# A change to a kernel

A Trainium2 kernel in raw Bass. Each change is traced through the code before it is run; then its result is given, and at the end why.

## The inputs

From the reference program:

~~~python
kernel_name = 'mk_lm_tower_d2_tok_ids256_r4_55a10f'
~~~

The reference program's inputs, by name, type and shape:

~~~text
x: int32 [8, 1024]
L0_tok_emb1: float32 [128, 64]
L0_tok_emb2: float32 [128, 64]
L0_tok_W: float32 [64, 128]
L0_tok_b: float32 [64]
L0_ffn_W1: float32 [64, 256]
L0_ffn_b1: float32 [256]
L0_ffn_Wg: float32 [256, 8]
L0_ffn_bg: float32 [8]
L0_ffn_Wd: float32 [8, 256, 64]
L0_ffn_bd: float32 [8, 64]
L1_attn_w1: float32 [128, 64]
L1_attn_b1: float32 [128]
L1_attn_wd: float32 [128, 1, 5]
L1_attn_bd: float32 [128]
L1_attn_gamma: float32 [128]
L1_attn_beta: float32 [128]
L1_attn_rmean: float32 [128]
L1_attn_rvar: float32 [128]
L1_attn_A: float32 [128]
L1_attn_Bm: float32 [128, 8]
L1_attn_Cm: float32 [128, 8]
L1_attn_Dv: float32 [128]
L1_attn_w2: float32 [64, 128]
L1_attn_b2: float32 [64]
L1_ffn_Wr: float32 [64, 64]
L1_ffn_br: float32 [64]
L1_ffn_W1: float32 [64, 64, 128]
L1_ffn_b1: float32 [64, 128]
L1_ffn_W2: float32 [64, 128, 64]
L1_ffn_b2: float32 [64, 64]
~~~

## The kernel

This version passes the check below. Parts that the changes do not touch are left out, as marked.

~~~python
from contextlib import ExitStack
import concourse.bass as bass
from concourse import mybir
ALU = mybir.AluOpType
ACT = mybir.ActivationFunctionType
AX = mybir.AxisListType.X
F32 = mybir.dt.float32
BF16 = mybir.dt.bfloat16
F16 = mybir.dt.float16
I32 = mybir.dt.int32
U32 = mybir.dt.uint32
P = 128
D = 64
SEQS, SEQ = 8, 1024
T = SEQ // P
HALVES = 2
TH = SEQS * T // HALVES
VOCAB = 128
HID = 256
CH = HID // P
E8 = 8
TAPS = 5
STATE = 8
EX = 64
HID2 = 128
TOP = 2
LN_EPS = 1e-5
BN_EPS = 1e-5
BLOCKS = TH * P * TOP // P + EX
GROUP = 4
GROUPS = BLOCKS // GROUP
IN_RANGE = "an expert is a count of 1 to 64 first blocks at or before a block, less one"
RING = 4
SLOTS = BLOCKS * P
W65 = D + 1
PARTS = 3
EX_BITS = 6
STAGE_E = 16
RSQRT_SEED = 0x5F3759DF
RSQRT_FIT = (1.87634855, -1.25160037, 0.37525265)
def lm_tower(nc, a, out):
    ctx = ExitStack()
    with ctx:
        def sb(name, shape, dt=F32):
            return ctx.enter_context(nc.sbuf_tensor(name, shape, dt))
        def sem(name):
            return ctx.enter_context(nc.semaphore(name))
        idx_dram = nc.dram_tensor("idx_dram", [2, SEQS * SEQ], BF16)
        xs_dram = [nc.dram_tensor(f"xs_dram{h}", [SLOTS, 2 * D], F16) for h in range(HALVES)]
        ys_dram = [nc.dram_tensor(f"ys_dram{h}", [SLOTS, D], F32) for h in range(HALVES)]
        table_parts = sb("table_parts", [VOCAB, 3, 2, D], BF16)
        ffn_w1 = sb("ffn_w1", [P, PARTS, HID], BF16)
        ffn_b1 = sb("ffn_b1", [P, CH])
        ffn_wg = sb("ffn_wg", [P, CH, E8])
# ... lines 55 to 66 left out
        moe_br = sb("moe_br", [P, EX])
        moe_w1 = sb("moe_w1", [P, PARTS, EX, HID2], BF16)
        moe_b1 = sb("moe_b1", [HID2, EX])
        moe_w2 = sb("moe_w2", [HID2, EX, D])
        ident = sb("ident", [P, P])
        ident16 = sb("ident16", [P, P], F16)
        before = sb("before", [P, P], BF16)
        ones = sb("ones", [P, P], BF16)
        iota_p = sb("iota_p", [P, 1])
        iota_e = sb("iota_e", [P, EX])
# ... lines 77 to 115 left out
        def early(rows_, cols, dt=F32):
            v = gst[0:rows_, used[0] // (EX * (TH + 1) // 2), used[0] % (EX * (TH + 1) // 2):][:, 0:cols]
            used[0] += cols
            return v if dt == F32 else v.bitcast(dt)
# ... lines 120 to 156 left out
        wide = [ctx.enter_context(nc.psum_tensor(f"wide{i}", [P, 512], F32)) for i in range(4)]
        trp = [ctx.enter_context(nc.psum_tensor(f"trp{i}", [P, 512], F32)) for i in range(2)]
        outp = [ctx.enter_context(nc.psum_tensor(f"outp{i}", [P, 512], F32)) for i in range(2)]
# ... lines 160 to 180 left out
        LN = ("attention", "experts8", "ssm", "router")
# ... lines 182 to 205 left out
        w1_loaded, w1_split, b2_loaded, split_step = sem("w1_loaded"), sem("w1_split"), sem("b2_loaded"), sem("split_step")
        out_ready, out_stored = sem("out_ready"), sem("out_stored")
        N_TOK_LOADS, N_SETUP_LOADS = 4, 23
        TURNED = (3, 2, 2, 2)
        SJ = 2 * T
        LAST = SEQS - 1
        HALF = T // 2
        def row(v):
            return v.rearrange("(a n) -> a n", a=1)
        def bcast_rows(v, n):
            return row(v).to_broadcast([n, v.shape[0]])
        class Group:
            def __init__(self, i, n):
                self.i, self.n = i, n
            def __add__(self, k):
                return self.n + k if self.i is None else 2 * self.i + (self.n + k)
            def count(self, per, k):
                return self.n * per + k if self.i is None else self.i * (2 * per) + (self.n * per + k)
            def of_parity(self):
                return self.n // 2 + 1 if self.i is None else self.i + (self.n // 2 + 1)
            def tiles(self):
                return slice(self.n * T, (self.n + 1) * T) if self.i is None else bass.ds(self.i * (2 * T) + self.n * T, T)
            def before(self):
                return Group(self.i, self.n - 1)
            def after(self):
                return Group(self.i, self.n + 1)
        def parity(g):
            return g.n % 2
        def turn_bank(k):
            return k % 2
        BATCH = 4
        ZEROS = SLOTS * D // P // (TH * D)
        class Batch:
            def __init__(self, i, n):
                self.i, self.n = i, n
            def __add__(self, k):
                return self.n + k if self.i is None else RING * self.i + (self.n + k)
            def place(self):
                return self.n % RING
            def landed(self, half):
                turns = half * GROUPS // RING + self.n // RING + 1
                return 16 * turns if self.i is None else 16 * self.i + 16 * turns
            def at(self, per=1):
                return (slice(self.n * per, (self.n + 1) * per) if self.i is None else
                        bass.ds(self.i * (RING * per) + self.n * per, per))
        def experts(eng, half, g, groups=1):
            return nc.values_load_multi_w_load_instructions(
                expert[half][0:1, g.at(GROUP) if groups == 1 else slice(g.n * GROUP, (g.n + groups) * GROUP)],
                engines=[eng.engine], min_val=0, max_val=EX - 1, skip_runtime_bounds_check_because=IN_RANGE)[1]
# ... lines 255 to 269 left out
        def alone(eng):
            eng.sem_inc(waits_passed, 1)
        block = ctx.enter_context(nc.Block())
        @block.sync
        def _(sp):
# ... lines 275 to 280 left out
            def load_idx(n):
                sp.dma_start(idx_row[:, :, n % 2 * SEQ:(n % 2 + 1) * SEQ],
                             idx_dram[:, n * SEQ:(n + 1) * SEQ].rearrange("(a k) n -> a k n", a=1).to_broadcast([P, 2, SEQ])
                             ).then_inc(idx_loaded[n % 2], 16)
            def next_idx(n):
                sp.wait_ge(hot_ready, n - 1)
                load_idx(n)
# ... lines 288 to 329 left out
            for half in range(HALVES):
# ... lines 331 to 335 left out
                def load(g):
                    sp.dma_start(xbt[:, g.place(), :], src[g.at()].rearrange("a r d -> (a r) d"),
                                 transpose=True).then_inc(xbt_loaded[g.place()], 16)
                def refill(g):
                    sp.wait_ge(hb_mm, g + (half * GROUPS + 1 - RING))
                    load(g)
                def store(g):
                    sp.wait_ge(yb_ready, g + (half * GROUPS + 3))
                    sp.dma_start(dst[g.at()].rearrange("a p n -> p (a n)"),
                                 yb[:, g.place(), :, :].rearrange("p j d -> p (j d)")).then_inc(yb_stored[g.place()], 16)
# ... lines 346 to 364 left out
        def _(pool):
            pool.memset(ident[:, :], 0.0).then_inc(consts, 1)
            pool.memset(before[:, :], 1.0).then_inc(consts, 1)
            pool.memset(ones[:, :], 1.0).then_inc(consts, 1)
            pool.wait_ge(consts, 3)
            pool.affine_select(out=ident[:, :], in_=ident[:, :], compare_op=ALU.not_equal, fill=1.0,
# ... lines 371 to 373 left out
            pool.iota(iota_p[:, :], [[0, 1]], base=0, channel_multiplier=1,
                      allow_small_or_imprecise_dtypes=True).then_inc(consts, 1)
            pool.iota(iota_e[:, :], [[1, EX]], base=0, channel_multiplier=0,
                      allow_small_or_imprecise_dtypes=True).then_inc(consts, 1)
            pool.iota(rank_e8[:, :], [[-1, E8]], base=E8, channel_multiplier=0,
                      allow_small_or_imprecise_dtypes=True).then_inc(consts, 1)
            pool.wait_ge(consts, 8)
            pool.tensor_copy(ident16[:, :], ident[:, :]).then_inc(consts, 1)
# ... lines 382 to 387 left out
            for c in range(EX // STAGE_E):
                pool.wait_ge(w1_loaded, 32 * (c + 1))
                for part in range(PARTS):
                    dst = moe_w1[:, part, c * STAGE_E:(c + 1) * STAGE_E, :].rearrange("p e n -> p (e n)")
                    pool.tensor_copy(dst, moe_w1f).then_inc(split_step, 1)
                    at += 1
# ... lines 394 to 423 left out
        def _(act):
# ... lines 425 to 436 left out
            def evacuate(q, stage):
                s = parity(q)
                for k in range(TURNED[stage]):
                    act.wait_ge(tr_ready[stage], q.count(TURNED[stage], k + 1))
                    if stage == 0:
                        dst, src = (xt, xt_high, xt_low)[k][s][:, :], trp[turn_bank(k)][:, :].bitcast(F16)
                    else:
                        dst, src = xt[s][:, k * 512:(k + 1) * 512], trp[turn_bank(k)][:, :].bitcast(F16)[:, 0:512]
                    act.activation(dst, src, ACT.Copy).then_inc(xt_ready[stage], 1)
            def tanh(q):
                s = parity(q)
                act.wait_ge(tok_mm, q + 1)
                act.activation(h[s][:, :, :].rearrange("p t d -> p (t d)"), outp[s][:, :], ACT.Tanh).then_inc(tanh_done, 1)
            def exponentials(q, batch, earlier=True):
                for i in range(batch * BATCH, (batch + 1) * BATCH):
                    act.wait_ge(s_ready, q.count(SJ, i + 1))
                    if i == 4 and not earlier:
                        act.wait_ge(wd_ready, CH)
                    if i >= 8 or earlier:
                        act.wait_ge(pv_done, q.count(SJ, i - 7))
                    act.activation(exps[i % 8], wide[i % 4][:, :], ACT.Exp, scale=D ** -0.5,
                                   accum_out=rowsum[:, i // T, i % T:i % T + 1]).then_inc(exp_done, 1)
            def context_sums(q, g):
                s = parity(q)
                if q.i is None and q.n == LAST:
                    act.wait_ge(rows_ready, 1)
                act.wait_ge(pv_done, q.count(SJ, (g + 1) * T))
                act.activation(ctx_t[s][:, g * 512:(g + 1) * 512], outp[s if g == 0 else 1 - s][:, :],
                               ACT.Copy).then_inc(ctx_summed, 1)
            def gelu(q):
                if q.n == 0:
                    act.wait_ge(setup_done, 1)
                    act.wait_ge(bd_loaded, 16 * (2 * CH + T))
                for g in range(2):
                    for c in range(CH):
                        b = g * 2 + c
                        act.wait_ge(h_ready, q.count(4, b + 1))
                        act.activation(ht[:, parity(q), c, g * 512:(g + 1) * 512], wide[b][:, :], ACT.Gelu,
                                       bias=ffn_b1[:, c:c + 1]).then_inc(gelu_done, 1)
            def gate_exp(q):
                s = parity(q)
                act.wait_ge(fd_ready, q + 1)
                act.activation(fe[s][:, :, :], fd[s][:, :, :], ACT.Exp).then_inc(fexp_done, 1)
            def selection(q):
                s = parity(q)
                act.wait_ge(selt_mm, q + 1)
                act.activation(selt[s][:, :], outp[s][0:T * E8, 64:64 + P], ACT.Copy).then_inc(selt_done, 1)
            def silu1(q):
                for g in range(2):
                    act.wait_ge(u_ready, q.count(2, g + 1))
                    act.activation(up[:, parity(q), pad + g * 512:pad + (g + 1) * 512], trp[g][:, :], ACT.Silu,
                                   bias=ssm_col[:, 0:1]).then_inc(silu1_done, 1)
            def silu2(q):
                s = parity(q)
                act.wait_ge(conv_done, q + 1)
                act.activation(ysilu[s], yconv[s], ACT.Silu, bias=ssm_bn[:, 1:2], scale=ssm_bn[:, 0:1]).then_inc(silu2_done, 1)
            def save_rows(q):
                act.activation(xn_all[:, q.tiles(), :], xs[parity(q)][:, :, 1:3, :].rearrange("p t k d -> p t (k d)"),
                               ACT.Copy).then_inc(xn_saved, 1)
            def unit(q, front=True, back=True, pre=True):
                prev = q.before()
                if front:
                    for batch in range(3):
                        exponentials(q, batch, earlier=back)
                if back:
                    evacuate(prev, 2)
                    silu1(prev)
                if front:
                    exponentials(q, 3, earlier=back)
                    context_sums(q, 0)
                    context_sums(q, 1)
                if back:
                    silu2(prev)
                if front:
                    evacuate(q, 1)
                    gelu(q)
                if pre:
                    tanh(q.after())
                if back:
                    evacuate(prev, 3)
                    save_rows(prev)
                if front:
                    gate_exp(q)
                if pre:
                    evacuate(q.after(), 0)
                if front:
                    selection(q)
            def route(half):
                for k in range(4):
                    act.wait_ge(cnt_mm, 4 * half + k + 1)
                    bank = (trp + outp)[k]
                    act.activation(cnt[:, :, 1 + 8 * k:1 + 8 * (k + 1)],
                                   bank[:, :].rearrange("p (t e) -> p e t", e=EX), ACT.Copy).then_inc(cnt_ready, 1)
                act.wait_ge(gdiff_ready, half + 1)
                act.activation(gates[:, half * TH:(half + 1) * TH, 2], gates[:, half * TH:(half + 1) * TH, 2],
                               ACT.Exp).then_inc(gexp_done, 1)
            tanh(Group(None, 0))
            act.wait_ge(setup_t, 5)
            act.activation(ssm_w1f, trp[0][:, 2 * P:3 * P], ACT.Copy).then_inc(setup_c, 1)
            act.activation(moe_b1[:, :], trp[0][:, 3 * P:3 * P + EX], ACT.Copy).then_inc(setup_c, 1)
            act.activation(ssm_w2t[:, :], trp[1][:, 0:D], ACT.Copy).then_inc(setup_c, 1)
            act.wait_ge(w_loaded, 16 * N_SETUP_LOADS)
            act.activation(ssm_bn[:, 2:3], ssm_col[:, 6:7], ACT.Exp).then_inc(decay_ready, 1)
            evacuate(Group(None, 0), 0)
            unit(Group(None, 0), back=False)
            act.wait_ge(zero_stored, 16 * HALVES * ZEROS)
            for n in range(1, LAST):
                unit(Group(None, n))
            route(0)
            unit(Group(None, LAST), pre=False)
            unit(Group(None, SEQS), front=False, pre=False)
            route(1)
            for half in range(HALVES):
                def hidden(g):
                    u = g.place()
                    es = experts(act, half, g)
                    act.wait_ge(hb_mm, g + (half * GROUPS + 1))
                    for j, e in enumerate(es):
                        last = act.activation(hbt[u][:, j * P:(j + 1) * P], wide[u][:, j * P:(j + 1) * P], ACT.Relu,
                                              bias=moe_b1[:, bass.ds(e, 1)])
                    last.then_inc(hb_ready, 1)
                pipeline(act, hidden)
        @block.tensor
        def _(pe):
            pe.wait_ge(consts, 9)
            pe.wait_ge(tok_loaded, 16 * N_TOK_LOADS)
            pe.transpose(trp[0][:, 0:P], emb[:, :], ident[:, :]).then_inc(setup_t, 1)
            pe.transpose(trp[0][:, P:P + D], tok_w[:, :], ident[0:D, 0:D]).then_inc(setup_t, 1)
            pe.wait_ge(setup_c, 2)
            for k in range(2):
                pe.matmul(outp[k][:, 0:D], emb_t[k * D:(k + 1) * D, :], tok_wt[k * D:(k + 1) * D, :],
                          start=True, stop=True).then_inc(table_mm, 1)
            pe.wait_ge(table_ready, 1)
            def transposes(q, stage, after_ssm=True):
                if stage == 1 and after_ssm:
                    pe.wait_ge(silu1_done, q.count(2, 0))
                for k in range(TURNED[stage]):
                    pe.wait_ge(xn_ready[stage], q.count(TURNED[stage], k + 1))
                    if k == 2:
                        pe.wait_ge(xt_ready[stage], q.count(TURNED[stage], 1))
                    alone(pe)
                    first = (1, 0, 2)[k] if stage == 0 else 1
                    for j in range(T if stage == 0 else HALF):
                        t = j if stage == 0 else k * HALF + j
                        rows_ = xs[parity(q)][:, t, first:first + 2, :].rearrange("p k d -> p (k d)")
                        last = pe.transpose(trp[turn_bank(k)][:, :].bitcast(F16)[:, j * P:(j + 1) * P], rows_, ident16[:, :])
                    last.then_inc(tr_ready[stage], 1)
            def xt_there(q, stage, k=None):
                pe.wait_ge(xt_ready[stage], q.count(TURNED[stage], TURNED[stage] if k is None else k + 1))
            def by_parts(out_, weights, moving, weights_move=False):
                for part in range(PARTS):
                    w = weights(part)
                    last = pe.matmul(out_, moving if weights_move else w, w if weights_move else moving,
                                     start=(part == 0), stop=(part == PARTS - 1))
                return last
            def embedding(q):
                s = parity(q)
                pe.wait_ge(hot_ready, q + 1)
                for t in range(T):
                    for k in range(2):
                        for part in range(3):
                            last = pe.matmul(outp[s][:, t * D:(t + 1) * D], hot[s][:, k, t * P:(t + 1) * P],
                                             table_parts[:, part, k, :], start=(k + part == 0), stop=(k + part == 3))
                last.then_inc(tok_mm, 1)
            def scores(q, i, earlier):
                s = parity(q)
                if i >= 4:
                    pe.wait_ge(exp_done, q.count(SJ, i - 3))
                elif earlier:
                    pe.wait_ge(d_done, q.count(T, i - 3))
                m, g = i % T, i // T
                pe.matmul(wide[i % 4][:, :], xt[s][:, m * P:(m + 1) * P], xt_high[s][:, g * 512:(g + 1) * 512],
                          start=True, stop=False)
                pe.matmul(wide[i % 4][:, :], xt[s][:, m * P:(m + 1) * P], xt_low[s][:, g * 512:(g + 1) * 512],
                          start=False, stop=True).then_inc(s_ready, 1)
            def weighted(q, i):
                s = parity(q)
                m, g = i % T, i // T
                half = slice(m % 2 * D, (m % 2 + 1) * D)
                pe.wait_ge(exp_done, q.count(SJ, i + 1))
                pe.matmul(outp[s if g == 0 else 1 - s][half, :], xn[s][:, m, 0:D], exps[i % 8],
                          start=(m < 2), stop=(m >= T - 2)).then_inc(pv_done, 1)
            def attention(q, earlier, back):
                def batch(f, b):
                    for i in range(b * BATCH, (b + 1) * BATCH):
                        f(i)
                def score(i):
                    scores(q, i, earlier)
                def weigh(i):
                    weighted(q, i)
                batch(score, 0)
                batch(score, 1)
                batch(weigh, 0)
                batch(score, 2)
                batch(weigh, 1)
                if back:
                    transposes(q.before(), 2)
                    ssm_in(q.before())
                batch(score, 3)
                batch(weigh, 2)
                batch(weigh, 3)
                context_turned(q, back)
            def context_turned(q, back):
                s = parity(q)
                if q.n == 0:
                    pe.wait_ge(setup_done, 1)
                    pe.wait_ge(bd_loaded, 16 * (2 * CH + T))
                    pe.wait_ge(wd_ready, CH)
                pe.wait_ge(ctx_summed, q.count(2, 2))
                if back:
                    pe.wait_ge(silu1_done, q.count(2, 0))
                for t in range(T):
                    last = pe.matmul(trp[0][:, t * D:(t + 1) * D], ctx_t[s][:, t * P:(t + 1) * P], fold[:, :],
                                     start=True, stop=True)
                last.then_inc(ctx_ready, 1)
            def hidden_layer(q, back):
                s = parity(q)
                transposes(q, 1, back)
                for g in range(2):
                    xt_there(q, 1, g)
                    for c in range(CH):
                        by_parts(wide[g * 2 + c][:, :], lambda part: ffn_w1[:, part, c * P:(c + 1) * P],
                                 xt[s][:, g * 512:(g + 1) * 512]).then_inc(h_ready, 1)
            def gate_logits(q, tiles):
                s = parity(q)
                pe.wait_ge(gelu_done, q.count(4, 4))
                for t in tiles:
                    for c in range(CH):
                        last = pe.matmul(outp[s][:, t * E8:(t + 1) * E8], ht[:, s, c, t * P:(t + 1) * P],
                                         ffn_wg[:, c, :], start=(c == 0), stop=(c == CH - 1), skip_group_check=True)
                if t == T - 1:
                    last.then_inc(flog_ready, 1)
            def expert_layer(q, tiles):
                for t in tiles:
                    if t >= 4:
                        pe.wait_ge(d_done, q.count(T, t - 3))
                    for c in range(CH):
                        last = pe.matmul(wide[t % 4][:, :], ht[:, parity(q), c, t * P:(t + 1) * P],
                                         ffn_wd[:, c, :, :].rearrange("p d e -> p (d e)"), start=(c == 0), stop=(c == CH - 1))
                    last.then_inc(d_ready, 1)
            def selection_turned(q):
                s = parity(q)
                pe.wait_ge(selp_ready, q + 1)
                alone(pe)
                pe.transpose(outp[s][0:T * E8, 64:64 + P], selp[s][:, :, :].rearrange("p t e -> p (t e)"), ident[:, :]).then_inc(selt_mm, 1)
            def expert_biases(q):
                s = parity(q)
                pe.wait_ge(selt_done, q + 1)
                pe.matmul(outp[s][:, :], selt[s][:, :], ffn_bd[:, :, :].rearrange("p t d -> p (t d)"),
                          start=True, stop=True).then_inc(bd_ready, 1)
            def ssm_in(q):
                xt_there(q, 2)
                for g in range(2):
                    by_parts(trp[g][:, :], lambda part: ssm_w1t[:, part, :],
                             xt[parity(q)][:, g * 512:(g + 1) * 512]).then_inc(u_ready, 1)
            def ssm_out(q):
                s = parity(q)
                pe.wait_ge(silu2_done, q + 1)
                for t in range(T):
                    pe.matmul(outp[s][:, t * D:(t + 1) * D], ysilu[s][:, t * P:(t + 1) * P], ssm_w2d[:, :],
                              start=(t == 0), stop=False, skip_group_check=True)
                pe.wait_ge(scan_done, q + 1)
                for t in range(T):
                    last = pe.matmul(outp[s][:, t * D:(t + 1) * D], gst[:, s, t * P:(t + 1) * P], ssm_w2bc[:, :],
                                     start=False, stop=(t == T - 1), skip_group_check=True)
                last.then_inc(mout_ready, 1)
            def router(q, token_rows=False):
                s = parity(q)
                if token_rows:
                    pe.wait_ge(tanh_done, q + 3)
                for t in range(T):
                    if t % HALF == 0:
                        xt_there(q, 3, t // HALF)
                    last = by_parts(outp[s][:, t * EX:(t + 1) * EX], lambda part: moe_wr[:, part, :],
                                    xt[s][:, t * P:(t + 1) * P], weights_move=True)
                last.then_inc(rlog_ready, 1)
            def unit(q, front=True, back=True, pre=True):
                prev = q.before()
                if front:
                    xt_there(q, 0)
                    attention(q, back, back)
                elif back:
                    transposes(prev, 2)
                    ssm_in(prev)
                if back:
                    ssm_out(prev)
                if front:
                    hidden_layer(q, back)
                if pre:
                    if back:
                        pe.wait_ge(mout_read, prev + 1)
                    embedding(q.after())
                if front:
                    gate_logits(q, range(HALF))
                if back:
                    transposes(prev, 3)
                if front:
                    gate_logits(q, range(HALF, T))
                    expert_layer(q, range(1))
                if back:
                    router(prev, pre)
                if front:
                    expert_layer(q, range(1, 4))
                if pre:
                    transposes(q.after(), 0)
                if front:
                    expert_layer(q, range(4, T))
                    selection_turned(q)
                    expert_biases(q)
            def route(half):
                pe.wait_ge(picks_ready, half + 1)
                for k in range(4):
                    for first in range(TOP):
                        last = pe.matmul((trp + outp)[k][:, :], ones[:, :],
                                         pick[first][:, 8 * k:8 * (k + 1), :].rearrange("p t e -> p (t e)"),
                                         start=(first == 0), stop=(first == TOP - 1))
                    last.then_inc(cnt_mm, 1)
                for k in range(4):
                    for first in range(TOP):
                        last = pe.matmul(wide[k][:, :], before[:, :],
                                         pick[first][:, 8 * k:8 * (k + 1), :].rearrange("p t e -> p (t e)"),
                                         start=(first == 0), stop=(first == TOP - 1))
                    last.then_inc(place_mm, 1)
                pe.wait_ge(eb_ready, half + 1)
                pe.matmul(outp[0][0:1, 0:BLOCKS], eb[:, :], ident[:, 0:BLOCKS], start=True, stop=True).then_inc(expert_mm, 1)
            embedding(Group(None, 0))
            pe.wait_ge(w_loaded, 16 * N_SETUP_LOADS)
            pe.transpose(trp[0][:, 2 * P:3 * P], ssm_w1[:, :], ident[:, :]).then_inc(setup_t, 1)
            pe.transpose(trp[1][:, 0:D], ssm_w2[:, :], ident[0:D, 0:D]).then_inc(setup_t, 1)
            pe.transpose(trp[0][:, 3 * P:3 * P + EX], moe_b1r, ident[0:EX, 0:EX]).then_inc(setup_t, 1)
            pe.wait_ge(setup_c, 5)
            transposes(Group(None, 0), 0)
            unit(Group(None, 0), back=False)
            for n in range(1, LAST):
                unit(Group(None, n))
            xt_there(Group(None, LAST), 0)
            route(0)
            pe.wait_ge(expert_ready, 1)
            unit(Group(None, LAST), pre=False)
            unit(Group(None, SEQS), front=False, pre=False)
            route(1)
            pe.wait_ge(expert_ready, HALVES)
            pe.wait_ge(moe_loaded, 16)
            pe.wait_ge(w1_split, EX // STAGE_E)
            def up_projection(half, g, es):
                u = g.place()
                pe.wait_ge(xbt_loaded[u], g.landed(half))
                pe.matmul(trp[0][:, :], ones[:, :], moe_w1[:, 0, 0:GROUP, :].rearrange("p e n -> p (e n)"),
                          start=True, stop=True)
                for j, e in enumerate(es):
                    last = by_parts(wide[u][:, j * P:(j + 1) * P],
                                    lambda part: moe_w1[:, part, bass.ds(e, 1), :].rearrange("p a n -> p (a n)"),
                                    xbt[:, u, j * P:(j + 1) * P])
                last.then_inc(hb_mm, 1)
            def down_projection(half, g, es):
                u, o = g.place(), g.n % 2
                pe.wait_ge(hb_ready, half * GROUPS + g.n + 1)
                pe.wait_ge(yb_ready, half * GROUPS + g.n + 1)
                for j, e in enumerate(es):
                    last = pe.matmul(outp[o][:, j * D:(j + 1) * D], hbt[u][:, j * P:(j + 1) * P],
                                     moe_w2[:, bass.ds(e, 1), :].rearrange("p a n -> p (a n)"), start=True, stop=True)
                last.then_inc(yb_mm, 1)
            for half in range(HALVES):
                behind = None
                for n in range(0, GROUPS, 2):
                    pair = experts(pe, half, Batch(None, n), groups=2)
                    for k in range(2):
                        up_projection(half, Batch(None, n + k), pair[k * GROUP:(k + 1) * GROUP])
                        if behind:
                            down_projection(half, Batch(None, n + k - 2), behind[k * GROUP:(k + 1) * GROUP])
                    behind = pair
                for k in range(2):
                    down_projection(half, Batch(None, GROUPS - 2 + k), behind[k * GROUP:(k + 1) * GROUP])
        @block.vector
        def _(dve):
            at = [0]
            base = [None]
            def step(ins):
                at[0] += 1
                ins.then_inc(dve_step, 1)
                dve.wait_ge(dve_step, at[0] if base[0] is None else base[0] + at[0])
            def all_done():
                dve.wait_ge(dve_step, at[0] if base[0] is None else base[0] + at[0])
            def lagging(ins):
                at[0] += 1
                ins.then_inc(dve_step, 1)
                dve.wait_ge(dve_step, at[0] - 1 if base[0] is None else base[0] + (at[0] - 1))
            def halves(op):
                for k in range(2):
                    lagging(op(slice(k * HALF, (k + 1) * HALF)))
            def looped(n, per, body):
                start = at[0]
                with dve.Fori(0, n) as it:
                    base[0] = it * per
                    body(it)
                    base[0] = None
                assert at[0] - start == per, at[0] - start
                at[0] = start + n * per
            step(dve.memset(ffn_bd[:, :, :], 0.0))
            dve.sem_inc(bd_zero, 1)
            step(dve.memset(zeros, 0.0))
            dve.sem_inc(zero_ready, 1)
            for s in range(2):
                step(dve.memset(xn[s][:, :, D:W65], 1.0))
            dve.wait_ge(ids_loaded, 16)
            step(dve.tensor_scalar(ids_i[:, 0, :], ids[:, :], 7, None, ALU.arith_shift_right))
            step(dve.tensor_scalar(ids_i[:, 1, :], ids[:, :], VOCAB - 1, None, ALU.bitwise_and))
            step(dve.tensor_copy(ids_f[:, 0, :], ids_i[:, 0, :]))
            step(dve.tensor_scalar(ids_f[:, 1, :], ids_f[:, 0, :], 0.0, float(VOCAB), ALU.is_lt, ALU.mult))
            step(dve.tensor_tensor(ids_f[:, 2, :], ids_f[:, 0, :], ids_f[:, 1, :], ALU.add))
            step(dve.tensor_scalar(ids_b[:, 0, :], ids_f[:, 2, :], 0.0, float(VOCAB - 1), ALU.max, ALU.min))
            dve.tensor_copy(ids_b[:, 1, :], ids_i[:, 1, :]).then_inc(ids_ready, 1)
            dve.wait_ge(table_mm, 2)
            step(dve.tensor_copy(table[:, 0, :], outp[0][:, 0:D]))
            step(dve.tensor_tensor(table[:, 1, :], outp[1][:, 0:D], tok_b[:, :], ALU.add))
            for part in range(3):
                step(dve.tensor_copy(table_parts[:, part, :, :], table[:, :, :]))
                if part < 2:
                    step(dve.tensor_tensor(table[:, :, :], table[:, :, :], table_parts[:, part, :, :], ALU.subtract))
            dve.sem_inc(table_ready, 1)
            def remaining_setup():
                dve.wait_ge(w_loaded, 16 * N_SETUP_LOADS)
                dve.memset(ssm_bn[:, 3:4], -0.5).then_inc(bn_var, 1)
                dve.tensor_scalar(ssm_bn[:, 4:5], ssm_col[:, 5:6], BN_EPS, None, ALU.add).then_inc(bn_var, 1)
                dve.wait_ge(bn_rstd, 1)
                step(dve.tensor_tensor(ssm_bn[:, 0:1], ssm_bn[:, 5:6], ssm_col[:, 2:3], ALU.mult))
                step(dve.tensor_tensor(ssm_bn[:, 4:5], ssm_col[:, 1:2], ssm_col[:, 4:5], ALU.subtract))
                step(dve.tensor_tensor(ssm_bn[:, 4:5], ssm_bn[:, 4:5], ssm_bn[:, 0:1], ALU.mult))
                step(dve.tensor_tensor(ssm_bn[:, 1:2], ssm_bn[:, 4:5], ssm_col[:, 3:4], ALU.add))
                step(dve.tensor_tensor(ssm_bc[:, 0, :], ssm_bc[:, 0, :], ssm_bc[:, 1, :], ALU.mult))
                step(dve.tensor_reduce(ssm_bn[:, 3:4], ssm_bc[:, 0, :], AX, ALU.add))
                dve.wait_ge(setup_c, 5)
                step(dve.tensor_scalar(ssm_w2bc[:, :], ssm_w2t[:, :], ssm_bn[:, 3:4], None, ALU.mult))
                step(dve.tensor_scalar(ssm_w2d[:, :], ssm_w2t[:, :], ssm_col[:, 7:8], None, ALU.mult))
                for src, parts in ((ffn_w1f, ffn_w1), (ssm_w1f, ssm_w1t), (moe_wrf, moe_wr)):
                    for part in range(PARTS):
                        step(dve.tensor_copy(parts[:, part, :], src))
                        if part < PARTS - 1:
                            step(dve.tensor_tensor(src, src, parts[:, part, :], ALU.subtract))
                dve.wait_ge(decay_ready, 1)
                dve.wait_ge(consts, 9)
                step(dve.tensor_tensor(fold[:, :], ident[:, 0:D], ident[:, D:P], ALU.add))
                dve.sem_inc(setup_done, 2)
            def bc(ap, shape):
                return ap.to_broadcast(shape)
            SH = [P, T, D]
            def layernorm(src, s):
                alone(dve)
                step(dve.tensor_reduce(stat[:, 0, :], src, AX, ALU.add))
                halves(lambda t: dve.scalar_tensor_tensor(xc[:, t, :], bc(stat[:, 0, t].unsqueeze(2), [P, HALF, D]), -1.0 / D,
                                                          src[:, t, :], ALU.mult, ALU.add))
                halves(lambda t: dve.tensor_tensor(xn[s][:, t, 0:D], xc[:, t, :], xc[:, t, :], ALU.mult))
                halves(lambda t: dve.tensor_reduce(stat[:, 1, t], xn[s][:, t, 0:D], AX, ALU.add))
                all_done()
                step(dve.tensor_scalar(stat[:, 1, :], stat[:, 1, :], 1.0 / D, LN_EPS, ALU.mult, ALU.add))
                x, y, t_, v = (stat[:, k, :] for k in (1, 2, 3, 5))
                step(dve.tensor_scalar(y.bitcast(I32), x.bitcast(I32), -0.5, float(RSQRT_SEED), ALU.mult, ALU.add))
                step(dve.tensor_tensor(t_, y, y, ALU.mult))
                step(dve.tensor_tensor(t_, t_, x, ALU.mult))
                step(dve.tensor_scalar(v, t_, RSQRT_FIT[2], RSQRT_FIT[1], ALU.mult, ALU.add))
                step(dve.tensor_tensor(v, v, t_, ALU.mult))
                step(dve.scalar_tensor_tensor(y, v, RSQRT_FIT[0], y, ALU.add, ALU.mult))
                step(dve.scalar_tensor_tensor(t_, y, -0.5, y, ALU.mult, ALU.mult))
                step(dve.tensor_tensor(t_, t_, x, ALU.mult))
                step(dve.scalar_tensor_tensor(y, t_, 1.5, y, ALU.add, ALU.mult))
                halves(lambda t: dve.tensor_tensor(xn[s][:, t, 0:D], xc[:, t, :],
                                                   bc(stat[:, 2, t].unsqueeze(2), [P, HALF, D]), ALU.mult))
            def split(stage, s):
                halves(lambda t: dve.tensor_copy(xs[s][:, t, 1, :], xn[s][:, t, 0:D]))
                halves(lambda t: dve.tensor_tensor(xs[s][:, t, 2, :], xn[s][:, t, 0:D], xs[s][:, t, 1, :], ALU.subtract))
                if stage > 0:
                    dve.sem_inc(xn_ready[stage], 1)
                all_done()
                dve.sem_inc(xn_ready[stage], 1)
                if stage == 0:
                    step(dve.tensor_copy(xs[s][:, :, 0, :], xs[s][:, :, 1, :]))
                    dve.sem_inc(xn_ready[stage], 1)
                    step(dve.tensor_copy(xs[s][:, :, 3, :], xs[s][:, :, 2, :]))
                    dve.sem_inc(xn_ready[stage], 1)
            def context(q):
                s = parity(q)
                dve.wait_ge(ctx_ready, q + 1)
                step(dve.tensor_tensor(stat[:, 4, :], rowsum[:, 0, :], rowsum[:, 1, :], ALU.add))
                step(dve.reciprocal(stat[:, 4, :], stat[:, 4, :]))
                step(dve.tensor_tensor(xc[:, :, :], trp[0][:, :].rearrange("p (t d) -> p t d", d=D),
                                       bc(stat[:, 4, :].unsqueeze(2), SH), ALU.mult))
                step(dve.tensor_tensor(h[s][:, :, :], h[s][:, :, :], xc[:, :, :], ALU.add))
            G = [P, T, E8]
            def gate_maximum(q):
                s = parity(q)
                dve.wait_ge(flog_ready, q + 1)
                lo = outp[s][:, 0:T * E8].rearrange("p (t e) -> p t e", e=E8)
                step(dve.tensor_tensor(gate[:, 0, :, :], lo, bc(ffn_bg[:, :].unsqueeze(1), G), ALU.add))
                step(dve.tensor_reduce(gate1[:, 0, :], gate[:, 0, :, :], AX, ALU.max))
                step(dve.tensor_tensor(fd[s][:, :, :], gate[:, 0, :, :], bc(gate1[:, 0, :].unsqueeze(2), G), ALU.subtract))
                dve.sem_inc(fd_ready, 1)
            def gate_choice(q):
                s = parity(q)
                step(dve.tensor_scalar(gate[:, 1, :, :], fd[s][:, :, :], 0.0, None, ALU.is_equal))
                step(dve.tensor_tensor(gate[:, 1, :, :], gate[:, 1, :, :], bc(rank_e8[:, :].unsqueeze(1), G), ALU.mult))
                step(dve.tensor_reduce(gate1[:, 1, :], gate[:, 1, :, :], AX, ALU.max))
                step(dve.tensor_tensor(gate[:, 2, :, :], gate[:, 1, :, :], bc(gate1[:, 1, :].unsqueeze(2), G), ALU.is_equal))
                dve.wait_ge(fexp_done, q + 1)
                step(dve.tensor_reduce(gate1[:, 2, :], fe[s][:, :, :], AX, ALU.add))
                step(dve.reciprocal(gate1[:, 3, :], gate1[:, 2, :]))
                step(dve.tensor_tensor(selp[s][:, :, :], gate[:, 2, :, :], bc(gate1[:, 3, :].unsqueeze(2), G), ALU.mult))
                dve.sem_inc(selp_ready, 1)
            def select(q, tiles):
                s = parity(q)
                def product(t):
                    dve.wait_ge(d_ready, q.count(T, t + 1))
                    return dve.tensor_tensor(dtmp[s][:, t % 2, :, :], wide[t % 4][:, :].rearrange("p (d e) -> p d e", d=D),
                                             bc(selp[s][:, t, :].unsqueeze(1), [P, D, E8]), ALU.mult)
                def total(t):
                    return dve.tensor_reduce(acc[:, t, :], dtmp[s][:, t % 2, :, :], AX, ALU.add)
# ... lines 952 to 959 left out
            def add_experts(q):
                s = parity(q)
                step(dve.tensor_tensor(h[s][:, :, :], h[s][:, :, :], acc[:, :, :], ALU.add))
                dve.wait_ge(bd_ready, q + 1)
                step(dve.tensor_tensor(h[s][:, :, :], outp[s][:, :].rearrange("p (t d) -> p t d", d=D), h[s][:, :, :], ALU.add))
            def convolution(q):
                s = parity(q)
                dve.wait_ge(silu1_done, q.count(2, 2))
                for k in range(TAPS):
                    for c in range(0, SEQ, 512):
                        dst, src, tap = yconv[s][:, c:c + 512], up[:, s, c + k:c + k + 512], ssm_taps[:, k:k + 1]
                        lagging(dve.tensor_scalar(dst, src, tap, None, ALU.mult) if k == 0 else
                                dve.scalar_tensor_tensor(dst, src, tap, dst, ALU.mult, ALU.add))
                all_done()
                dve.sem_inc(conv_done, 1)
            def scan(q):
                s = parity(q)
                dve.wait_ge(silu2_done, q + 1)
                step(dve.tensor_tensor_scan(gst[:, s, 0:SEQ], bc(ssm_bn[:, 2:3], [P, SEQ]), ysilu[s], 0.0, ALU.mult, ALU.add))
                dve.sem_inc(scan_done, 1)
            def add_ssm(q):
                s = parity(q)
                dve.wait_ge(mout_ready, q + 1)
                if q.n * T == TH:
                    dve.wait_ge(split_step, EX // STAGE_E * (2 * PARTS - 1))
                step(dve.tensor_tensor(h[s][:, :, :], outp[s][:, :].rearrange("p (t d) -> p t d", d=D), h[s][:, :, :], ALU.add))
                step(dve.tensor_tensor(h_all[:, q.tiles(), :], h[s][:, :, :], bc(ssm_b2[:, :].unsqueeze(1), SH), ALU.add))
                dve.sem_inc(mout_read, 1)
                layernorm(h_all[:, q.tiles(), :], s)
                split(3, s)
            def logits(q):
                s = parity(q)
                dve.wait_ge(rlog_ready, q + 1)
                step(dve.tensor_tensor(lg[s][:, :, :], outp[s][:, :].rearrange("p (t e) -> p t e", e=EX),
                                       bc(moe_br[:, :].unsqueeze(1), [P, T, EX]), ALU.add))
            def top_two(q):
                s = parity(q)
                alone(dve)
                for t in range(T):
                    last = dve.max(v8[s][:, t, :], lg[s][:, t, :])
                step(last)
                alone(dve)
                for t in range(T):
                    last = dve.max_index(i8[s][:, t, :], v8[s][:, t, :], lg[s][:, t, :])
                step(last)
                step(dve.tensor_copy(top_val[:, q.tiles(), :], v8[s][:, :, 0:TOP]))
                step(dve.tensor_copy(top_idx[:, q.tiles(), :], i8[s][:, :, 0:TOP]))
            def one_hot(q):
                s = parity(q)
                dve.wait_ge(idx_loaded[s], q.of_parity() * 16)
                step(dve.tensor_scalar(hot[s][:, :, :], idx_row[:, :, s * SEQ:(s + 1) * SEQ], iota_p[:, 0:1], None, ALU.is_equal))
                dve.sem_inc(hot_ready, 1)
            def first_rows(q):
                s = parity(q)
                dve.wait_ge(tanh_done, q + 1)
                layernorm(h[s][:, :, :], s)
                if q.n > 1:
                    dve.wait_ge(tr_ready[3], TURNED[3] * (q.n - 1))
                    dve.wait_ge(xn_saved, q.n - 1)
                split(0, s)
            def unit(q, front=True, back=True, pre=True):
                prev, s = q.before(), parity(q)
                if back:
                    layernorm(h[1 - s][:, :, :], 1 - s)
                    split(2, 1 - s)
                if back and 0 < prev.n != LAST - 1:
                    top_two(prev.before())
                if back:
                    convolution(prev)
                if front:
                    context(q)
                if back:
                    scan(prev)
                if pre:
                    one_hot(q.after())
                if front:
                    layernorm(h[s][:, :, :], s)
                    split(1, s)
                if back:
                    add_ssm(prev)
                if pre:
                    first_rows(q.after())
                if front:
                    gate_maximum(q)
                if back:
                    logits(prev)
                if front:
                    gate_choice(q)
                    select(q, range(T))
                    add_experts(q)
                if back and prev.n in (LAST - 2, LAST):
                    top_two(prev)
            def route(half):
                tiles = slice(half * TH, (half + 1) * TH)
                OH = [P, TH, EX]
# ... lines 1055 to 1075 left out
                for k in range(4):
                    dve.wait_ge(place_mm, 4 * half + k + 1)
                    step(dve.tensor_tensor(place[:, 8 * k:8 * (k + 1), :], wide[k][:, :].rearrange("p (t e) -> p t e", e=EX),
                                           cum[:, :, 8 * k:8 * (k + 1)].rearrange("p e t -> p t e"), ALU.add))
                dve.wait_ge(expert_mm, half + 1)
# ... lines 1081 to 1112 left out
            unit(Group(None, LAST), pre=False)
            unit(Group(None, SEQS), front=False, pre=False)
            route(1)
            for u in range(RING):
# ... lines 1117 to 1120 left out
                def results(g):
                    u, o = g.place(), g.n % 2
                    es = experts(dve, half, g)
                    dve.wait_ge(yb_mm, g + (half * GROUPS + 1))
                    dve.wait_ge(yb_stored[u], g.landed(half))
                    for j, e in enumerate(es):
                        last = dve.tensor_tensor(yb[:, u, j, :], outp[o][:, j * D:(j + 1) * D],
                                                 moe_b2[:, bass.ds(e, 1), :].rearrange("p a n -> p (a n)"), ALU.add)
                    last.then_inc(yb_ready, 1)
# ... lines 1130 to 1139 left out
def kernel(**inputs):
# ... lines 1141 to 1146 left out
    for name, v in inputs.items():
        v = _np.ascontiguousarray(v)
        arrays[f"in_{name}"] = v
        handles[name] = nc.dram_tensor(f"in_{name}", v.shape, _mybir.dt.from_np(v.dtype), kind="ExternalInput").ap()
    result = nc.dram_tensor("out_0", (SEQS, SEQ, D), F32, kind="ExternalOutput").ap()
# ... lines 1152 to 1155 left out
~~~

## The check

Each version is built for the chip and then run in the instruction-level simulator with its race detector on. The run must end, and the outputs must be finite and agree with the reference within bounds. A version can fail by a data race, a semaphore race, a deadlock, NaN or inf, wrong values, a read of memory that it has not written, or a refusal by the build. The simulator fills memory that was never written with NaN and refuses most reads of bytes that still belong to an earlier tile.

## Change 1, to the kernel above

~~~diff
--- before.py
+++ after.py
@@ -689,17 +689,28 @@
                 for g in range(2):
                     by_parts(trp[g][:, :], lambda part: ssm_w1t[:, part, :],
                              xt[parity(q)][:, g * 512:(g + 1) * 512]).then_inc(u_ready, 1)
-            def ssm_out(q):
-                s = parity(q)
+            def keep_warm(n):
+                for _ in range(n):
+                    pe.matmul(wide[0][:, :], ones[:, :], ffn_w1[:, 0:2, :].rearrange("p a n -> p (a n)"), start=True, stop=True)
+            def ssm_out(q, warm):
+                s = parity(q)
+                if warm:
+                    keep_warm(3)
                 pe.wait_ge(silu2_done, q + 1)
                 for t in range(T):
                     pe.matmul(outp[s][:, t * D:(t + 1) * D], ysilu[s][:, t * P:(t + 1) * P], ssm_w2d[:, :],
                               start=(t == 0), stop=False, skip_group_check=True)
+                if warm:
+                    keep_warm(6)
                 pe.wait_ge(scan_done, q + 1)
                 for t in range(T):
+                    if warm and t == HALF:
+                        keep_warm(2)
                     last = pe.matmul(outp[s][:, t * D:(t + 1) * D], gst[:, s, t * P:(t + 1) * P], ssm_w2bc[:, :],
                                      start=False, stop=(t == T - 1), skip_group_check=True)
                 last.then_inc(mout_ready, 1)
+                if warm:
+                    keep_warm(12)
             def router(q, token_rows=False):
                 s = parity(q)
                 if token_rows:
@@ -719,7 +730,7 @@
                     transposes(prev, 2)
                     ssm_in(prev)
                 if back:
-                    ssm_out(prev)
+                    ssm_out(prev, front and q.n > 1)
                 if front:
                     hidden_layer(q, back)
                 if pre:
@@ -728,15 +739,16 @@
                     embedding(q.after())
                 if front:
                     gate_logits(q, range(HALF))
+                    expert_layer(q, range(1))
                 if back:
                     transposes(prev, 3)
                 if front:
                     gate_logits(q, range(HALF, T))
-                    expert_layer(q, range(1))
+                    expert_layer(q, range(1, 2))
                 if back:
                     router(prev, pre)
                 if front:
-                    expert_layer(q, range(1, 4))
+                    expert_layer(q, range(2, 4))
                 if pre:
                     transposes(q.after(), 0)
                 if front:
~~~

### Trace

1. The diff, hunk by hunk.
- Hunk 1 adds `keep_warm(n)`: n matmuls into `wide[0][:, :]`, stationary `ones`, moving `ffn_w1[:, 0:2, :]`, each `start=True, stop=True`, with no semaphore. `ssm_out` gains `warm` and calls it with 3 before the `silu2_done` wait, 6 before the `scan_done` wait, 2 at `t == HALF`, and 12 after `mout_ready`.
- Hunk 2 passes `front and q.n > 1` as `warm`.
- Hunk 3 issues `expert_layer` tile 0 (`wide[0]`) before `transposes(prev, 3)` and tile 1 (`wide[1]`) before `router`. Tiles 2 and 3 stay after the router.

2. Operand legality. `ones` is [128, 128] BF16 and is the stationary operand. `ffn_w1` is `[P, PARTS, HID]` BF16. The slice 0:2 gives 2 x 256 adjacent columns, and the rearrange gives [128, 512]. The output is [128, 512] F32, which is 2048 bytes, exactly one bank. The Trainium skill's PSUM page allows a matmul output of up to 512 fp32 columns in one bank. Both operands have 128 partitions as the contraction. The operands are legal.

3. Who writes those operands? `ones` is set by `pool.memset(ones...)`, and the PE starts with `pe.wait_ge(consts, 9)`. `ffn_w1` is filled in `remaining_setup` by `step(dve.tensor_copy(parts[:, part, :], src))`, for parts 0, 1 and 2. `dve.sem_inc(setup_done, 2)` comes after the waited steps. `context_turned` at q.n = 0 holds the PE on `pe.wait_ge(setup_done, 1)`. The first warm unit is n = 2, so both operands are written and ordered. The printed code never writes `ffn_w1` again. Its values are weights, and the column sums go to a bank that nobody reads before it is overwritten.

4. When do the warm matmuls run? The calls are n = 0 (`back=False`, so no `ssm_out`), n = 1 (`warm` is False), n = 2 to 6 (True), LAST = 7 (`pre=False`, front True, so True), and SEQS = 8 (`front=False`, so False). Every warm unit runs `attention(q, back, back)` on the PE just before `ssm_out`.

5. Can ACT still be reading `wide[0]` for the exponentials? In unit n, scores 0, 4, 8 and 12 use `wide[0]`. The last weighing, i = 15, waits `exp_done >= q.count(16, 16)`. For n = 2 that is 2*16 + 16 = 48. All 16 exps of the unit have then completed, exp 12 (the last reader of `wide[0]`) among them. `ssm_out` comes after that wait on the same queue. For n = 7 the value is 128, with the same result. There is no bank conflict with ACT here.

6. Can DVE still be reading `wide[0]` in `select` of the previous unit? Tiles 0 and 4 live there. `scores(q, 0, True)` waits `d_done >= q.count(T, -3)`. For n = 2 that is 13: 8 of unit 0 plus 5 of unit 1, which covers tile 4. The body that increments `d_done` is in the left-out lines after `total`, but this is the same guard under which score 0 overwrites the bank, and the warm writes come later still. DVE cannot have a new product of unit n pending, since `d_ready` for tile 0 of unit n is raised only after these writes.

7. Route before LAST: `place_mm` results in `wide[0]` are read by DVE. The PE waits `expert_ready >= 1` before unit 7. Where that rises is left out, so it is not relied on: the unit's scores write `wide[0]` first, ACT reads them, and steps 5 and 6 apply. The change adds no earlier write of that bank than score 0.

8. Next reader after `keep_warm(12)`: `hidden_layer` runs `by_parts(wide[0]...)` with `start=(part == 0)` and then increments `h_ready`. ACT's gelu waits `h_ready >= q.count(4, 1)`; for n = 2 that is 9. Do the unsignalled warm matmuls finish before that increment? The skill's TensorE page says MATMULs start and complete in program order, so the third part's completion follows all 12. The first part clears the bank's bits and overwrites, so no column sum remains in h. The bank holds no value anyone wants between attention and here.

9. The open accumulation in `outp[s]`. `ssm_out` starts at t = 0 with `start=True` and continues with `start=False` through both loops. The warm matmuls in between use `start=True` on `wide[0]`. The skill's PSUM page says the zero region is only the bank containing the output. `wide[0]` and `outp[s]` are separate full 2 KiB tensors, hence separate banks. The bits of `outp[s]` survive, and the partial sums still add.

10. Semaphores in hunk 1. `last` in the second loop is still the t = 7 matmul, since `keep_warm` does not assign it; `mout_ready` rises once, after the 8 products. The warm matmuls wait on nothing, so they create no cycle.

11. Does tile 0 of the expert layer, moved earlier, overwrite a bank gelu is reading? `gate_logits(q, range(HALF))` issues `pe.wait_ge(gelu_done, q.count(4, 4))` first; for n = 2 that is 12. All four gelu reads of `wide[0..3]` are finished and all of `ht[:, s]` is written. Tile 0 writes `wide[0]` after that wait, and tile 1 writes `wide[1]`. `ffn_wd` is ordered by `wd_ready` in unit 0.

12. Does the d_ready count change? The order remains 0, 1, 2, 3, 4..7, once each: `range(1)`, `range(1, 2)`, `range(2, 4)`, `range(4, T)`. DVE waits `q.count(T, t + 1)` in that order. With `back=False` (n = 0) the pieces are contiguous and equally complete. Only tiles t >= 4 wait on `d_done`, and those stay where they were, after `flog_ready` is raised. Tile 1 before `router` needs no wait, so `rlog_ready` cannot be blocked by it. The cycle question closes.

13. Does the split of gate logits suffer? Each t forms its own c = 0, 1 group in `outp[s]`. Expert tile 0 sits between whole groups and in another bank. `flog_ready` is raised from `last` inside `gate_logits` itself. Transposes use `trp`, and the router uses `outp` of the other parity; neither meets `wide[0]` or `wide[1]`. DVE's `product(0)` may have `d_ready` early, but it also follows `gate_choice` in its own program order.

14. Weighing. No fault was found. The riskiest new access is the unsignalled write of `wide[0]` in `keep_warm`. It is closed in front by `pe.wait_ge(exp_done, q.count(SJ, i + 1))` at i = 15 together with the `d_done` wait of score 0, and behind by in-order matmul completion before `h_ready`. The small remaining doubt is the unseen body of `select` and the detector's view of unsignalled matmuls. The forecast is a pass.

Verdict before the run: it passes the check (chance of passing: 95 in 100).

### Result

The version passed the check. It also gave the right result on a Trainium2 chip.

## Why change 1 passed

A near version failed with a data race:

~~~text
RaceCondition: Single-core race (core 0)
READ(moe_w1) without proper synchronization with prior op WRITE(moe_w1) which is Pool instruction #18, but this READ is only synchronized with Pool instructions through #17.
Prior Instruction I-386 :  PL TensorCopy wait:S[w1_loaded]>=32 out=[dt.bfloat16@moe_w1_set:[[24576, 128], [1, 2048]]] in=[dt.float32@h_all_set+2048:[[4096, 128], [1, 2048]]]  update:S[split_step]++1
Current Instruction I-3070 :  PE Matmult out=[dt.float32@wide0_set:[[512, 128], [1, 512]]] in=[dt.bfloat16@moe_w1_set:[[24576, 128], [1, 512]], dt.bfloat16@ones_set:[[128, 128], [1, 128]]] start_tensor_calc=True stop_tensor_calc=True tile_size=(128, 128) tile_position=(0, 0) 
~~~

From that version to this one:

~~~diff
--- before.py
+++ after.py
@@ -692,5 +692,5 @@
             def keep_warm(n):
                 for _ in range(n):
-                    pe.matmul(wide[0][:, :], ones[:, :], moe_w1[:, 0, 0:4, :].rearrange("p e n -> p (e n)"), start=True, stop=True)
+                    pe.matmul(wide[0][:, :], ones[:, :], ffn_w1[:, 0:2, :].rearrange("p a n -> p (a n)"), start=True, stop=True)
             def ssm_out(q, warm):
                 s = parity(q)
~~~

The warm matmuls add reads that wait on nothing themselves, so their moving operand must be finished before the first warm unit, n = 2. `ffn_w1` is. DVE writes it in `remaining_setup` through `step(...)`, which waits for each instruction, and only then runs `dve.sem_inc(setup_done, 2)`. PE passes `pe.wait_ge(setup_done, 1)` in `context_turned` at q.n = 0.

The near version read `moe_w1[:, 0, 0:4, :]` instead. Pool writes that tensor with `pool.tensor_copy(dst, moe_w1f).then_inc(split_step, 1)`. The message pairs I-386, a write of the first 2048 columns, with I-3070, a read of the first 512 into `wide0_set`. It says PE was synchronized with Pool only through #17, while the write is #18. In the passing kernel the MoE reads of `moe_w1` stand after `pe.wait_ge(w1_split, EX // STAGE_E)`, which comes after all units, so it cannot cover `keep_warm`.

The written bank is also safe. `weighted` at i = 15 waits for all 16 exponentials of the unit before the warm writes, and `by_parts` with `start=(part == 0)` overwrites the sums before `h_ready` rises. The deciding rule, as the message shows it for PE and Pool, is that one engine's read needs a wait covering another engine's earlier write.

The trace in hindsight. The forecast was right. Step 3 decided it: it asked who writes `ffn_w1` and found the `setup_done` wait before n = 2. Steps 5, 6 and 8 close the bank before and after the warm writes; 48, 128, 13 and 9 recount correctly.

Step 12 is false in one phrase: "With `back=False` (n = 0) the pieces are contiguous". `gate_logits(q, range(HALF, T))` stands between `expert_layer(q, range(1))` and `expert_layer(q, range(1, 2))`. Nothing depends on it, since the tile order is unchanged.

Step 6 leans partly on the left-out body of `select`; step 7 declines to rely on a left-out line. The pass settles for the checked run the doubt in step 14 about the detector and unsignalled matmuls; the separate chip run reports the right result.

To carry over. When filler matmuls without waits are added to a queue, find the writer of each operand and the wait already passed on that queue before the first filler; a wait that stands later in the program does not cover them.
